# A change to a kernel

A Trainium2 kernel in raw Bass. Each change is traced through the code before it is run; then its result is given, and at the end why.

## The inputs

From the reference program:

~~~python
kernel_name = 'mk_recurrent_d2_jaxref_r8_bc4d9f'
~~~

The reference program's inputs, by name, type and shape:

~~~text
L0_attn_x: float32 [16, 256, 128]
L0_attn_gamma: float32 [128]
L0_attn_w_q: float32 [128, 1024]
L0_attn_w_kv: float32 [128, 2048]
L0_attn_null_kv: float32 [16, 4, 64]
L0_attn_q_scale: float32 [64]
L0_attn_k_scale: float32 [64]
L0_attn_w_out: float32 [1024, 128]
L0_ffn_gate_W: float32 [128, 8]
L0_ffn_gate_b: float32 [8]
L0_ffn_W1: float32 [8, 128, 512]
L0_ffn_b1: float32 [8, 512]
L0_ffn_W2: float32 [8, 512, 128]
L0_ffn_b2: float32 [8, 128]
L1_attn_Wq: float32 [128, 128]
L1_attn_Wk: float32 [128, 128]
L1_attn_Wv: float32 [128, 128]
L1_attn_Wfc: float32 [128, 128]
L1_attn_bfc: float32 [128]
L1_attn_gamma: float32 [128]
L1_attn_beta: float32 [128]
L1_ffn_Wg: float32 [128, 8]
L1_ffn_W1: float32 [8, 128, 512]
L1_ffn_b1: float32 [8, 512]
L1_ffn_W2: float32 [8, 512, 128]
L1_ffn_b2: float32 [8, 128]
~~~

## The kernel

This version passes the check below. Parts that the changes do not touch are left out, as marked.

~~~python
import concourse.bass as bass
from concourse import mybir
from contextlib import ExitStack
F32, I32 = mybir.dt.float32, mybir.dt.int32
ACT, ALU, AX = mybir.ActivationFunctionType, mybir.AluOpType, mybir.AxisListType
NB, N, D = 16, 256, 128
P = 128
T = NB * N
NT = T // P
H, DH = 16, 64
HC = H // 2
NNULL = 2
E, DFF = 8, 512
FC = DFF // P
BLK = 256
# ... lines 16 to 21 stand in the diff
RSQRT_MAGIC = float(0x5F3759DF)
NTHR = T // BLK
C_ID, C_TRI, C_NB, C_M1, C_W8, C_RS, C_THR, C_JJ = 0, 128, 256, 320, 576, 584, 840, 856
C_END = C_JJ + (NBLK1 + 1)
GROUPS = [(0, [8 * (g // 2) + g % 2 + 2 * k for k in range(4)]) for g in range(4)] + \
         [(1, [4 * (g // 2) + g % 2 + 2 * k for k in range(2)]) for g in range(8)]
NG = len(GROUPS)
NU, NQ = 12, 8
def proj_order(with_next):
    uses = []
    for g in range(NG):
        if with_next and g < NU // 2:
            uses += [("unit", 2 * g), ("unit", 2 * g + 1)]
# ... lines 35 to 43 left out
def block_kernel(nc, a):
    xe = nc.dram_tensor("expert_rows", (NBLK1 * BLK, D), F32).ap()
    ye = nc.dram_tensor("expert_out", (NBLK1 * BLK, D), F32).ap()
# ... lines 47 to 49 left out
    with ctx:
# ... lines 51 to 54 left out
        bank = [ctx.enter_context(nc.psum_tensor(f"bank{i}", [P, 512], F32)) for i in range(8)]
        RING, SBANK, OBANK, MISC, TRB = bank[0:2], bank[2:4], bank[4:6], bank[6], bank[7]
        const = sb("const", [P, C_END])
        ident, tri = const[:, C_ID:C_ID + P], const[:, C_TRI:C_TRI + P]
# ... lines 59 to 61 left out
        XN = sb("XN", [P, NT, D])
# ... lines 63 to 76 left out
        owner = sb("owner", [1, NBLK1 + 1], I32)
# ... lines 78 to 80 left out
        def take(n, rows=P):
            at[0] += n
            assert at[0] <= ARENA, at[0]
            return arena[0:rows, at[0] - n:at[0]]
# ... lines 85 to 107 left out
        nm = take(32)
        den = take(32)
        ntmp = take(64)
        pn = take(64)
        rden = take(32)
        pnT = take(P, 2 * H)
        nkp = take(P, 2 * H)
        attn_end = at[0]
        XN2 = raw_flat = arena[:, 0:NT * D].rearrange("p (t n) -> p t n", t=NT)
        XNT = arena[:, NT * D:2 * NT * D]
        zeros = arena[:, 2 * NT * D:2 * NT * D + 512]
        at[0] = 0
# ... lines 120 to 129 stand in the diff
        wq1, wk1, wv1, wfc = (take(D) for _ in range(4))
        xa1 = take(2 * N).rearrange("p (i n) -> p i n", i=2)
        qk1 = take(2 * 2 * N).rearrange("p (i n) -> p i n", i=2)
        v1 = take(3 * N).rearrange("p (i n) -> p i n", i=3)
        s1b = take(2 * 384).rearrange("p (i n) -> p i n", i=2)
        p1b = take(2 * 384).rearrange("p (i n) -> p i n", i=2)
        pt1 = take(384)
        nm1, den1, rd1 = (take(4) for _ in range(3))
        LG, EQ, M1, M2, R1, R2 = (take(256) for _ in range(6))
        TOT, INC = take(512), take(512)
        MX, KM, MX2, PZ = (take(32) for _ in range(4))
        CNT = take(64)
        CMP = take(320)
        route_end = at[0]
        LG0 = arena[:, route0_at:route0_at + 3400]
        S = {n: sem(n) for n in (
            "const_in", "x_in0", "x_in1", "gate_in", "gate1_in", "w_in", "zero_done", "xe_zero", "ones_ready", "c15_ready", "dve_step",
            "xn_ready", "xn2_ready", "tok_T", "tok_evac", "tok2_T", "tok2_evac", "logits_full", "mask_ready",
            "rank_full", "nk_ready", "nk_full", "nk_evac", "slots_ready", "scattered",
# ... lines 149 to 155 stand in the diff
            "fc_full", "attn1_done", "gate_exp", "out_ready", "out_done", "wexp")}
        class Chain:
            def __init__(self, eng, s):
                self.eng, self.s, self.n = eng, s, 0
            def __call__(self, ins):
                ins.then_inc(self.s, 1)
                self.n += 1
                self.eng.wait_ge(self.s, self.n)
        def ring_pos(with_next):
            return {u: i for i, u in enumerate(proj_order(with_next))}
        def ring_use(b, use, with_next=True):
            if isinstance(b, int) and b == -1:
                return use[1] if use[0] == "unit" else NU + use[1]
            return RING_START + b * RING_STEP + ring_pos(with_next)[use]
        def ring_bank(use, with_next=True, start=False):
# ... lines 171 to 173 left out
        def pairs(eng, first, last, body):
            n = (last - first + 1) // 2
            if n > 0:
                with eng.Fori(0, n) as i:
                    body(i * 2 + first, first % 2)
                    body(i * 2 + (first + 1), (first + 1) % 2)
            if (last - first + 1) % 2:
                body(last, last % 2)
        def rsqrt(eng, link, out, x, t1, t2, seed=True):
            if seed:
                link(eng.tensor_scalar(t1.bitcast(I32), x.bitcast(I32), 1, None, ALU.logical_shift_right))
                link(eng.tensor_scalar(out.bitcast(I32), t1.bitcast(I32), -1.0, RSQRT_MAGIC, ALU.mult, ALU.add))
            for _ in range(3):
                link(eng.tensor_tensor(t1, out, out, ALU.mult))
                link(eng.tensor_tensor(t2, t1, x, ALU.mult))
                link(eng.tensor_scalar(t1, t2, -0.5, 1.5, ALU.mult, ALU.add))
                link(eng.tensor_tensor(out, out, t1, ALU.mult))
        def layer_norm(v, link, src, dst, i0, n, done):
            for i in range(i0, i0 + n):
                ins = v.bn_stats(ST6[:, i], src[:, i])
# ... lines 194 to 198 left out
            link(v.tensor_scalar(VE[:, s], MV[:, s, 1], EPS, None, ALU.add))
            rsqrt(v, link, RSTD[:, s], VE[:, s], T1[:, s], T2[:, s])
            for i in range(i0, i0 + n):
                v.tensor_scalar(dst[:, i], src[:, i], MV[:, i, 0:1], RSTD[:, i:i + 1],
                                ALU.subtract, ALU.mult).then_inc(done, 1)
        def route(v, link, layer, mem, M1, M2):
            LG, EQ, R1, R2, TOT, INC, MX, KM, MX2, PZ, CNT, CMP = mem
            c = lambda lo, n: const[:, lo:lo + n]
            te = lambda x: x.rearrange("p (t e) -> p t e", e=E)
            et = lambda x: x.rearrange("p (e t) -> p e t", e=E)
            w8 = c(C_W8, E).unsqueeze(1).to_broadcast([P, NT, E])
            up = lambda x: x.unsqueeze(2).to_broadcast([P, NT, E])
            nch = 1 + layer
            def first_max(M, lg, mx):
                link(v.tensor_reduce(mx, te(lg), AX.X, ALU.max))
                link(v.tensor_tensor(te(EQ), te(lg), up(mx), ALU.is_equal))
                link(v.tensor_tensor(te(EQ), te(EQ), w8, ALU.mult))
                link(v.tensor_reduce(KM, te(EQ), AX.X, ALU.max))
                v.tensor_tensor(te(M), te(EQ), up(KM), ALU.is_equal).then_inc(S["mask_ready"], 1)
            base = 0 if layer == 0 else 1
            first_max(M1, LG, MX)
            if layer:
                v.wait_ge(S["mask_ready"], base + 1)
                link(v.scalar_tensor_tensor(out=R2, in0=M1, scalar=3.0 * NEG, in1=LG, op0=ALU.mult, op1=ALU.add))
                first_max(M2, R2, MX2)
                link(v.tensor_tensor(te(R1), te(LG), up(MX), ALU.subtract))
                v.tensor_copy(R2, R1).then_inc(S["gate_exp"], 1)
                v.wait_ge(S["wexp"], 1)
                link(v.tensor_reduce(PZ, te(R1), AX.X, ALU.add))
                link(v.reciprocal(KM, PZ))
                link(v.tensor_tensor(te(R1), te(R1), up(KM), ALU.mult))
                link(v.tensor_tensor(EQ, R1, M1, ALU.mult))
                link(v.tensor_reduce(G1W, te(EQ), AX.X, ALU.add))
                v.wait_ge(S["mask_ready"], base + 2)
                link(v.tensor_tensor(EQ, R1, M2, ALU.mult))
                link(v.tensor_reduce(G2W, te(EQ), AX.X, ALU.add))
                link(v.scalar_tensor_tensor(out=PZ, in0=G1W, scalar=1e-9, in1=G2W, op0=ALU.add, op1=ALU.add))
# ... lines 236 to 238 left out
            v.wait_ge(S["rank_full"], layer + 1)
            for k in range(nch):
                tot, inc = TOT[:, 256 * k:256 * k + 256], INC[:, 256 * k:256 * k + 256]
                link(v.tensor_copy(et(tot), te(SBANK[1][:, 256 * k:256 * k + 256]).rearrange("p t e -> p e t")))
                link(v.tensor_tensor_scan(inc, c(C_RS, 256), tot, 0.0, ALU.mult, ALU.add))
# ... lines 244 to 246 left out
            if layer:
                inc = INC[:, 256:512]
                link(v.tensor_tensor(et(inc), et(inc), CNT[:, 0:8].unsqueeze(2).to_broadcast([P, E, NT]), ALU.add))
                cnt = CNT[:, 16:24]
                link(v.tensor_tensor(cnt, CNT[:, 0:8], CNT[:, 8:16], ALU.add))
                link(v.tensor_scalar(cnt, cnt, float(CAP), None, ALU.min))
            cm = CMP[:, 0:E * NTHR].rearrange("p (e k) -> p e k", e=E)
            link(v.tensor_tensor(cm, cnt.unsqueeze(2).to_broadcast([P, E, NTHR]),
                                 c(C_THR, NTHR).unsqueeze(1).to_broadcast([P, E, NTHR]), ALU.is_gt))
            nblk, bend, bst = CNT[:, 24:32], CNT[:, 32:40], CNT[:, 40:48]
            link(v.tensor_reduce(nblk, cm, AX.X, ALU.add))
            link(v.tensor_tensor_scan(bend, ones[:, 0:E], nblk, 0.0, ALU.mult, ALU.add))
            link(v.tensor_tensor(bst, bend, nblk, ALU.subtract))
            link(v.tensor_scalar(bst, bst, float(BLK), None, ALU.mult))
            nj = NBLK1 + 1
            cj = CMP[0:1, 0:nj * E].rearrange("p (j e) -> p j e", e=E)
            link(v.tensor_tensor(cj, const[0:1, C_JJ:C_JJ + nj].unsqueeze(2).to_broadcast([1, nj, E]),
                                 bend[0:1].unsqueeze(1).to_broadcast([1, nj, E]), ALU.is_ge))
            link(v.tensor_reduce(EQ[0:1, 0:nj], cj, AX.X, ALU.add))
            link(v.tensor_scalar(EQ[0:1, 0:nj], EQ[0:1, 0:nj], float(E - 1), None, ALU.min))
            link(v.tensor_copy(owner[:, :], EQ[0:1, 0:nj]))
            for k in range(nch):
                M = (M1, M2)[k]
                inc = INC[:, 256 * k:256 * k + 256]
                link(v.tensor_tensor(te(R1), te(SBANK[0][:, 256 * k:256 * k + 256]),
                                     et(inc).rearrange("p e t -> p t e"), ALU.add))
                link(v.tensor_tensor(EQ, R1, M, ALU.mult))
                link(v.tensor_reduce(PZ, te(EQ), AX.X, ALU.add))
                link(v.tensor_tensor(te(EQ), te(M), bst.unsqueeze(1).to_broadcast([P, NT, E]), ALU.mult))
                link(v.tensor_reduce(KM, te(EQ), AX.X, ALU.add))
                link(v.tensor_tensor(KM, KM, PZ, ALU.add))
                if layer:
                    link(v.tensor_scalar(MX, PZ, float(CAP), None, ALU.is_lt))
                    W = (G1W, G2W)[k]
                    link(v.tensor_tensor(W, W, MX, ALU.mult))
                    link(v.tensor_scalar(MX, MX, -BIG, BIG, ALU.mult, ALU.add))
                    link(v.tensor_tensor(KM, KM, MX, ALU.add))
                v.tensor_copy(slots[:, k, :], KM).then_inc(S["slots_ready"], 1)
        def scatter_rows(pool, layer):
            pool.wait_ge(S["slots_ready"], (1, 3)[layer])
            for k in range(1 + layer):
                for i in range(NT):
                    pool.indirect_dma_start(
                        xe[:, :], bass.IndirectOffsetOnAxis(ap=slots[:, k, i:i + 1], axis=0), XN[:, i, :], None,
# ... lines 291 to 421 stand in the diff
                LG0[:, 2432:2496], LG0[:, 2496:2816]]
        mem1 = [LG, EQ, R1, R2, TOT, INC, MX, KM, MX2, PZ, CNT, CMP]
        RB = lambda b: bass.ds(b * N, N)
        block = ctx.enter_context(nc.Block())
        @block.sync
        def _(sp):
            sp.dma_start(const[:, :], a["const"]).then_inc(S["const_in"], 16)
            for h in range(2):
                s = slice(h * NT // 2, (h + 1) * NT // 2)
                sp.dma_start(RS_[:, s], x_v[:, s]).then_inc(S[f"x_in{h}"], 16)
            sp.dma_start(gateb, a["L0_ffn_gate_b"].unsqueeze(0).to_broadcast([P, E])).then_inc(S["gate_in"], 16)
            sp.dma_start(gamma0, a["L0_attn_gamma"].unsqueeze(1)).then_inc(S["gate_in"], 16)
            sp.dma_start(gw0, a["L0_ffn_gate_W"]).then_inc(S["gate_in"], 16)
            for h in range(2):
                sp.dma_start(qscale[64 * h:64 * h + 64], a["L0_attn_q_scale"].unsqueeze(1)).then_inc(S["w_in"], 16)
                sp.dma_start(kscale[64 * h:64 * h + 64], a["L0_attn_k_scale"].unsqueeze(1)).then_inc(S["w_in"], 16)
# ... lines 438 to 444 left out
            sp.dma_start(xe.rearrange("(p r) d -> p (r d)", p=P).rearrange("p (r c) -> p r c", c=512 if (NBLK1 * 2 * D) % 512 == 0 else 256),
                         zeros[:, 0:(512 if (NBLK1 * 2 * D) % 512 == 0 else 256)].unsqueeze(1).to_broadcast(
                             [P, NBLK1 * 2 * D // (512 if (NBLK1 * 2 * D) % 512 == 0 else 256), (512 if (NBLK1 * 2 * D) % 512 == 0 else 256)])).then_inc(S["xe_zero"], 16)
# ... lines 448 to 458 left out
            pairs(sp, 0, 2 * m - 1, attn_step)
# ... lines 460 to 466 left out
            sp.dma_start(gamma1, a["L1_attn_gamma"].unsqueeze(1)).then_inc(S["l1w_in"], 16)
            sp.dma_start(beta1, a["L1_attn_beta"].unsqueeze(1)).then_inc(S["l1w_in"], 16)
            sp.dma_start(bfc, a["L1_attn_bfc"].unsqueeze(0).to_broadcast([P, D])).then_inc(S["l1w_in"], 16)
            sp.dma_start(gw1, a["L1_ffn_Wg"]).then_inc(S["gate1_in"], 16)
            ffn_sync(sp, 0, NBLK0, 0)
# ... lines 472 to 479 left out
            pairs(sp, 0, NB - 3, attn1_step)
            sp.wait_ge(S["scattered"], 16 * 3 * NT)
            ffn_sync(sp, 1, NBLK1, NBLK0)
# ... lines 483 to 489 left out
        def _(pool):
# ... lines 491 to 494 left out
            def square(a_, i, p_use, first):
# ... lines 496 to 501 left out
            def unit_len(a_, t):
                pool.wait_ge(S["seed_done"], a_ * 2 + (t + 1))
                y, n = rn[:, t], 0
                for _ in range(3):
                    for out, i0, i1, op in ((nw1, y, y, ALU.mult), (nw2, nw1, xh[:, t], ALU.mult),
                                            (nw1, nw2, c15, ALU.add), (y, y, nw1, ALU.mult)):
# ... lines 508 to 510 left out
            def normalise(a_, t):
                for k in range(4):
                    pool.tensor_tensor(qkn[:, t, 512 * k:512 * k + 512].rearrange("p (h d) -> p h d", d=DH),
                                       raw[:, t, 512 * k:512 * k + 512].rearrange("p (h d) -> p h d", d=DH),
                                       rn[:, t, 8 * k:8 * k + 8].unsqueeze(2).to_broadcast([P, 8, DH]),
                                       ALU.mult).then_inc(S["qn_done"], 1)
            def lengths(a_, use):
                for i in range(6):
                    square(a_, i, use(i), False)
                unit_len(a_, 0)
                normalise(a_, 0)
                for i in range(6, 8):
                    square(a_, i, use(i), False)
                unit_len(a_, 1)
                normalise(a_, 1)
            lengths(0, lambda i: ring_use(-1, ("unit", i)))
            pool.wait_ge(S["xe_zero"], 16)
            scatter_rows(pool, 0)
# ... lines 529 to 544 stand in the diff
            def gate_logits(layer, first, gw, XT):
                def logits(g):
                    pe.wait_ge(S["tok_evac"], first + g + 1)
                    for i in range(4 * g, 4 * g + 4):
                        mm = pe.matmul(MISC[:, E * i:E * i + E], XT[:, P * i:P * i + P], gw, start=True, stop=True)
                    return mm
                for g in range(NT // 4):
                    pe.wait_ge(S["xn_ready"], layer * NT + 4 * g + 4)
                    if g >= 2:
                        pe.wait_ge(S["tok_evac"], first + g - 1)
                    for i in range(4):
                        mm = pe.transpose(RING[g % 2][:, P * i:P * i + P], XN[:, 4 * g + i, :], ident)
                    mm.then_inc(S["tok_T"], 1)
                    if layer == 0:
# ... lines 559 to 561 left out
                        for i in range(4):
                            mm = pe.transpose(OBANK[g % 2][:, P * i:P * i + P], XN2[:, 4 * g + i, :], ident)
                        mm.then_inc(S["tok2_T"], 1)
# ... lines 565 to 567 left out
            def ranks(layer, M1, M2):
                pe.wait_ge(S["mask_ready"], (1, 3)[layer])
                for k, M in enumerate((M1, M2)[:1 + layer]):
                    pe.matmul(SBANK[0][:, 256 * k:256 * k + 256], tri, M, start=True, stop=True)
                    mm = pe.matmul(SBANK[1][:, 256 * k:256 * k + 256], ones[:, :], M, start=True, stop=True)
                mm.then_inc(S["rank_full"], 1)
# ... lines 574 to 578 left out
            pe.transpose(TRB[:, 0:2 * H], nkp, ident[0:2 * H, 0:2 * H]).then_inc(S["nk_full"], 1)
            ranks(0, M1_0, None)
            pe.wait_ge(S["tok2_evac"], NT // 4)
            def unit(a_, p, u, use, b_):
                t, k = UNITS[u]
                if not (isinstance(b_, int) and b_ == -1 and u < 2):
# ... lines 585 to 587 left out
            def turn_qk(a_, s, use, b_):
# ... lines 589 to 591 left out
                for c in range(4):
                    mm = pe.transpose(RING[use][:, P * c:P * c + P], qkn[:, t, 512 * k + P * c:512 * k + P * c + P],
                                      ident)
                mm.then_inc(S["ring_full"], 1)
            def scores(b, p, g):
                t, heads = GROUPS[g]
                n = P * (t + 1)
                for k, h in enumerate(heads):
                    r = 64 * (h % 2)
                    mm = pe.matmul(SBANK[g % 2][:, n * k:n * k + n], qT[r:r + 64, p, h // 2, t * P:(t + 1) * P],
                                   kT[r:r + 64, p, h // 2, 0:n], start=True, stop=True)
                mm.then_inc(S["s_full"], 1)
            def head_start(b, p, b_, with_next_prev=True):
                pe.wait_ge(S["ring_evac"], ring_use(b_, ("qk", NQ - 1)) + 1)
                for t in range(2):
                    for c in range(HC):
                        mm = pe.matmul(MISC[:, 32 * t + 4 * c:32 * t + 4 * c + 4], qT[:, p, c, t * P:(t + 1) * P],
                                       nkT[:, 4 * c:4 * c + 4], start=True, stop=True)
                mm.then_inc(S["sn_full"], 1)
                scores(b, p, 0)
                scores(b, p, 1)
            def turn_p(b, g):
                pe.wait_ge(S["exp_done"], b * NG + (g + 1))
                for k in range(4):
                    mm = pe.transpose(TRB[:, P * k:P * k + P], Pb[:, g % 2, P * k:P * k + P], ident)
                mm.then_inc(S["pt_full"], 1)
# ... lines 618 to 626 left out
            def turn_null(b, t):
                pe.wait_ge(S["pn_done"], b * 2 + (t + 1))
                pe.transpose(MISC[0:2 * H, 0:P], pn[:, 32 * t:32 * t + 32], ident).then_inc(S["pnT_full"], 1)
            def weigh_null(b, t):
                pe.wait_ge(S["pnT_evac"], b * 2 + (t + 1))
                for o in range(2):
                    mm = pe.matmul(OBANK[o][:, :], pnT, nvb[:, 512 * o:512 * o + 512], start=False, stop=True,
                                   skip_group_check=True)
                mm.then_inc(S["o_full"], 1)
            def turn_o(b, t, wn):
                pe.wait_ge(S["on_done"], b * 2 + (t + 1))
                for o in range(2):
                    pe.wait_ge(S["ring_evac"], ring_use(b, ("out", t, o), wn) - 1)
                    for c in range(4):
                        mm = pe.transpose(RING[ring_bank(("out", t, o), wn)][:, P * c:P * c + P],
                                          On[:, 512 * o + P * c:512 * o + P * c + P], ident)
                    mm.then_inc(S["ring_full"], 1)
            def project(b, t, wn):
                pe.wait_ge(S["ring_evac"], ring_use(b, ("out", t, 1), wn) + 1)
                for c in range(HC):
                    mm = pe.matmul(MISC[:, 0:D], OnT[:, c], wo0[:, c], start=(c == 0), stop=(c == HC - 1))
                mm.then_inc(S["y_full"], 1)
            def step(b, p, wn=True):
                for g in range(NG):
                    if g + 2 < NG:
                        pe.wait_ge(S["ttr_done"], b * NG + (g + 1))
                        scores(b, p, g + 2)
                    if wn and g < NU // 2:
                        for u in (2 * g, 2 * g + 1):
                            if u == 0:
                                pe.wait_ge(S[f"xa_in{1 - p}"], xa_count(p))
                            unit(b + 1, 1 - p, u, ring_bank(("unit", u)), b)
                    if g == 4:
                        turn_null(b, 0)
                    if g == 5:
                        pe.wait_ge(S["on_done"], b * 2 + 1)
                    if g:
                        weigh(b, p, g - 1)
                    if g == 4:
                        weigh_null(b, 0)
                    if g == 6:
                        turn_o(b, 0, wn)
                    if g == 7:
                        pe.wait_ge(S["sn_full"], b + 1)
                        project(b, 0, wn)
                    if wn and g in QK_SLOTS:
                        for s in QK_SLOTS[g]:
                            turn_qk(b + 1, s, ring_bank(("qk", s)), b)
                    turn_p(b, g)
                turn_null(b, 1)
                weigh(b, p, NG - 1)
                weigh_null(b, 1)
                if wn:
                    head_start(b + 1, 1 - p, b)
                    pe.wait_ge(S["sn_step"], (b + 1) * 2 + 1)
                turn_o(b, 1, wn)
                project(b, 1, wn)
# ... lines 684 to 694 left out
            with pe.Fori(0, (NB - 2) // 2) as i:
                xa_loop["i"] = i
                step(i * 2, 0)
                step(i * 2 + 1, 1)
            for b in range(NB - 2, NB):
                xa_loop["i"] = b // 2
                step(b, b % 2, wn=b + 1 < NB)
            pe.wait_ge(S["y_evac"], 2 * NB)
            ffn_tensor(pe, NBLK0, 0, loads0)
            pe.wait_ge(S["gate1_in"], 16)
            pe.wait_ge(S["ye_evac"], NBLK0)
# ... lines 706 to 708 left out
            QK, VB, SC, PT, OB = bank[0], bank[1], bank[4], bank[5], bank[6]
            def qkv1(b, p, n):
# ... lines 711 to 713 left out
                for t in range(2):
                    mm = pe.matmul(VB[:, t * D:(t + 1) * D], xa1[:, p, t * P:(t + 1) * P], wv1, start=True, stop=True)
                mm.then_inc(S["qkv1_full"], 1)
# ... lines 717 to 721 left out
            def weigh1(b, p):
                pe.wait_ge(S["exp1_done"], b + 1)
                for k in range(3):
                    mm = pe.transpose(PT[:, P * k:P * k + P], p1b[:, p, P * k:P * k + P], ident)
                mm.then_inc(S["pt1_full"], 1)
                pe.wait_ge(S["pt1_evac"], b + 1)
                for t, k, j in ((0, 0, 0), (1, 1, 0), (1, 2, 1)):
                    mm = pe.matmul(OB[:, t * D:(t + 1) * D], pt1[:, P * k:P * k + P],
                                   v1[:, p, j * D:(j + 1) * D], start=(j == 0), stop=(j == t))
                mm.then_inc(S["o1_full"], 1)
            def step1(b, p, i, more=2):
                if more >= 2:
# ... lines 734 to 736 left out
                if more >= 1:
# ... lines 738 to 746 left out
            with pe.Fori(0, (NB - 2) // 2) as i:
                step1(i * 2, 0, i)
                step1(i * 2 + 1, 1, i)
            for b in range(NB - 2, NB):
                step1(b, b % 2, b // 2, more=NB - 1 - b)
            def fc(g):
# ... lines 753 to 755 left out
                for i in range(4):
                    mm = pe.matmul(bank[6 + g % 2][:, P * i:P * i + P], XN1T[:, 512 * g + P * i:512 * g + P * i + P], wfc,
                                   start=True, stop=True)
                mm.then_inc(S["fc_full"], 1)
            pe.wait_ge(S["o1_done"], NB)
            for g in range(NT // 4):
# ... lines 762 to 764 left out
                for i in range(4):
                    mm = pe.transpose(bank[4 + g % 2][:, P * i:P * i + P], AO[:, 4 * g + i, :], ident)
                mm.then_inc(S["ao_T"], 1)
# ... lines 768 to 771 left out
            ffn_tensor(pe, NBLK1, NBLK0, loads1)
        @block.scalar
        def _(act):
# ... lines 775 to 777 left out
            def ring_out(kind, n, use, bnk, a_=None, p=None):
                act.wait_ge(S["ring_full"], use + 1)
                src = RING[bnk]
                if kind == "unit":
                    t, k = UNITS[n]
                    dst = raw[:, t, 512 * k:512 * k + 512] if k < 4 else Vt[:, p, t, 512 * (k - 4):512 * (k - 3)]
                    ins = act.activation(dst, src[:, :], ACT.Copy)
                elif kind == "qk":
                    t, k = n // 4, n % 4
                    s4 = src[:, :].rearrange("p (c n) -> p c n", c=4)
# ... lines 788 to 791 left out
                else:
                    ins = act.activation(OnT[:, 4 * n:4 * n + 4], src[:, :].rearrange("p (c n) -> p c n", c=4), ACT.Copy)
                ins.then_inc(S["ring_evac"], 1)
            def probs(b, g):
# ... lines 796 to 798 left out
                for k, h in enumerate(heads):
                    ins = act.activation(Pb[:, g % 2, n * k:n * k + n], Sb[:, g % 2, n * k:n * k + n], ACT.Exp,
                                         bias=nm_t(t, h), scale=-1.0,
# ... lines 802 to 810 left out
            def step(b, p, wn=True):
                for g in range(NG):
                    probs(b, g)
                    if wn and g < NU // 2:
                        for u in (2 * g, 2 * g + 1):
                            ring_out("unit", u, ring_use(b, ("unit", u)), ring_bank(("unit", u)), p=1 - p)
                    if g == 3:
                        null_probs(b, 0)
                    if g == 6:
                        for o in range(2):
                            ring_out("out", o, ring_use(b, ("out", 0, o), wn), ring_bank(("out", 0, o), wn))
                    if wn and g in QK_SLOTS:
                        for s in QK_SLOTS[g]:
                            ring_out("qk", s, ring_use(b, ("qk", s)), ring_bank(("qk", s)), p=1 - p)
                null_probs(b, 1)
                for o in range(2):
                    ring_out("out", o, ring_use(b, ("out", 1, o), wn), ring_bank(("out", 1, o), wn))
# ... lines 828 to 832 left out
            pairs(act, 0, NB - 3, step)
            step(NB - 2, 0)
            step(NB - 1, 1, wn=False)
            ffn_scalar(act, NBLK0, 0, loads0)
# ... lines 837 to 850 left out
            def exp1(b, p):
                act.wait_ge(S["ttr1_done"], b + 1)
                act.activation(p1b[:, p, 0:P], s1b[:, p, 0:P], ACT.Exp, bias=nm1[:, 2 * p:2 * p + 1], scale=-1.0,
                               accum_out=den1[:, 2 * p:2 * p + 1])
                act.activation(p1b[:, p, P:P + N], s1b[:, p, P:P + N], ACT.Exp, bias=nm1[:, 2 * p + 1:2 * p + 2], scale=-1.0,
                               accum_out=den1[:, 2 * p + 1:2 * p + 2]).then_inc(S["exp1_done"], 1)
            def step1(b, p, more=True):
                if more:
# ... lines 859 to 863 left out
            pairs(act, 0, NB - 3, step1)
            for b in range(NB - 2, NB):
                step1(b, b % 2, more=False)
            for g in range(NT // 4):
                act.wait_ge(S["ao_T"], g + 1)
                act.activation(XN1T[:, 512 * g:512 * g + 512], bank[4 + g % 2][:, :], ACT.Identity, bias=beta1,
                               scale=gamma1).then_inc(S["ao_evac"], 1)
            ffn_scalar(act, NBLK1, NBLK0, loads1)
# ... lines 872 to 876 left out
        def _(v):
# ... lines 878 to 894 left out
            link(v.tensor_reduce(VE[0:R, 0:1], LG0[0:R, 3000:3128], AX.X, ALU.add))
# ... lines 896 to 901 left out
            link(v.tensor_tensor(mem0[0].rearrange("p (t e) -> p t e", e=E),
                                 MISC[:, 0:256].rearrange("p (t e) -> p t e", e=E),
                                 gateb.unsqueeze(1).to_broadcast([P, NT, E]), ALU.add))
            v.wait_ge(S["ones_ready"], 1)
            route(v, link, 0, mem0, M1_0, None)
            def sums(a_, i):
                t, k = UNITS[i]
                v.wait_ge(S["sq_done"], a_ * NQ + (i + 1))
                v.tensor_reduce(ss[:, t, 8 * k:8 * k + 8], sq[:, i % 2].rearrange("p (h d) -> p h d", d=DH),
                                AX.X, ALU.add).then_inc(S["ss_done"], 1)
                if k == 3:
# ... lines 913 to 919 left out
                    v.tensor_scalar(rn[:, t].bitcast(I32), rn[:, t].bitcast(I32), -1.0, RSQRT_MAGIC,
                                    ALU.mult, ALU.add).then_inc(S["seed_done"], 1)
            DEN_STEP = 8
            def seed_count(a_, t, k):
                if isinstance(a_, int) and a_ == 0:
                    return 2 * t + k + 1
                return (a_ - 1) * DEN_STEP + (4 + 2 * t + k + 1)
            def den_count(b, t, k, wn):
                base = 4 + 4 if wn else 4
                return b * DEN_STEP + (base + 2 * t + k + 1)
# ... lines 930 to 936 left out
            def rows_max(b, g):
# ... lines 938 to 941 left out
                for k, h in enumerate(heads):
                    ins = v.tensor_tensor_reduce(out=Sb[:, g % 2, n * k:n * k + n], in0=SBANK[g % 2][:, n * k:n * k + n],
                                                 in1=alibi[:, h, N - n:N], scale=-1.0,
                                                 scalar=nmn[:, 16 * t + h:16 * t + h + 1], op0=ALU.add, op1=ALU.min,
                                                 accum_out=nm[:, 16 * t + h:16 * t + h + 1])
                ins.then_inc(S["ttr_done"], 1)
            def null_sub(b, t):
                v.wait_ge(S["ttr_done"], b * NG + (4 if t == 0 else NG))
                v.tensor_tensor(ntmp[:, 32 * t:32 * t + 32].rearrange("p (h n) -> p h n", n=2),
                                nm[:, 16 * t:16 * t + 16].unsqueeze(2).to_broadcast([P, H, 2]),
                                nsn[:, 32 * t:32 * t + 32].rearrange("p (h n) -> p h n", n=2),
                                ALU.subtract).then_inc(S["nsub_done"], 1)
            def denominators(b, t, wn):
                v.wait_ge(S["pn_done"], b * 2 + (t + 1))
                d = rden[:, 16 * t:16 * t + 16]
                v.tensor_reduce(d, pn[:, 32 * t:32 * t + 32].rearrange("p (h n) -> p h n", n=2), AX.X, ALU.add)\
# ... lines 958 to 960 left out
                v.tensor_tensor(d, d, den[:, 16 * t:16 * t + 16], ALU.add).then_inc(S["den_step"], 1)
# ... lines 962 to 966 left out
            def out_norm(b, t):
                v.wait_ge(S["o_full"], b * 2 + (t + 1))
                v.wait_ge(S["rd1_done"], b * 2 + (t + 1))
                for o in range(2):
                    ins = v.tensor_tensor(On[:, 512 * o:512 * o + 512].rearrange("p (h d) -> p h d", d=DH),
                                          OBANK[o][:, :].rearrange("p (h d) -> p h d", d=DH),
                                          rden[:, 16 * t + 8 * o:16 * t + 8 * o + 8].unsqueeze(2).to_broadcast([P, 8, DH]),
                                          ALU.mult)
                ins.then_inc(S["on_done"], 1)
            def y_out(b, t):
                v.wait_ge(S["y_full"], b * 2 + (t + 1))
                v.tensor_copy(RS_[:, bass.ds(b * 2 + t, 1), :].rearrange("p t d -> p (t d)"), MISC[:, 0:D])\
                 .then_inc(S["y_evac"], 1)
            def step(b, p, wn=True):
                for g in range(NG):
                    if g + 1 < NG:
                        rows_max(b, g + 1)
                    if g == 2:
                        null_sub(b, 0)
                    if g == NG - 2:
                        null_sub(b, 1)
                    if wn and 1 <= g <= 4:
                        sums(b + 1, 2 * g - 2)
                        sums(b + 1, 2 * g - 1)
                    if g == 5:
                        denominators(b, 0, wn)
                        out_norm(b, 0)
                    v.wait_ge(S["pt_full"], b * NG + (g + 1))
                    v.tensor_copy(PTb[:, g % 2, :], TRB[:, :]).then_inc(S["pt_evac"], 1)
                    if g == 3:
                        null_turned(b, 0)
                    if g == 8:
                        y_out(b, 0)
                null_turned(b, 1)
                denominators(b, 1, wn)
                out_norm(b, 1)
                if wn:
                    null_scores(b + 1)
                    rows_max(b + 1, 0)
                y_out(b, 1)
# ... lines 1007 to 1010 left out
            pairs(v, 0, NB - 3, step)
            step(NB - 2, 0)
            step(NB - 1, 1, wn=False)
            ffn_vector(v, NBLK0, 0, loads0)
# ... lines 1015 to 1017 left out
            def combine(q, done):
# ... lines 1019 to 1021 left out
                return v.tensor_tensor(xr[:, s], xr[:, s], RS_[:, s], ALU.add)
# ... lines 1023 to 1034 left out
            def rows_max1(b, p):
                v.wait_ge(S["s1_full"], b + 1)
                v.sem_inc(S["scores_seen"], 1)
                v.tensor_tensor_reduce(out=s1b[:, p, 0:P], in0=bank[4][:, 0:P], in1=mask1[:, P:2 * P], scale=-SCL,
                                       scalar=-NEG, op0=ALU.add, op1=ALU.min, accum_out=nm1[:, 2 * p:2 * p + 1])
                v.tensor_tensor_reduce(out=s1b[:, p, P:P + N], in0=bank[4][:, P:P + N], in1=mask1[:, :], scale=-SCL,
                                       scalar=-NEG, op0=ALU.add, op1=ALU.min, accum_out=nm1[:, 2 * p + 1:2 * p + 2])\
                 .then_inc(S["ttr1_done"], 1)
            def residual(b, p, i3):
# ... lines 1044 to 1047 left out
                for t in range(2):
                    ins = v.scalar_tensor_tensor(out=AO[:, bass.ds(b * 2 + t, 1), :].rearrange("p t d -> p (t d)"),
                                                 in0=bank[6][:, t * D:(t + 1) * D], scalar=rd1[:, 2 * p + t:2 * p + t + 1],
                                                 in1=v1[:, i3, t * D:(t + 1) * D], op0=ALU.mult, op1=ALU.add)
                ins.then_inc(S["o1_done"], 1)
            def step1(b, p, more=2):
                if more >= 1:
# ... lines 1055 to 1058 left out
                if more >= 2:
# ... lines 1060 to 1064 left out
            pairs(v, 0, NB - 3, step1)
            for b in range(NB - 2, NB):
                step1(b, b % 2, more=NB - 1 - b)
# ... lines 1068 to 1070 left out
            for g in range(NT // 4):
                v.wait_ge(S["fc_full"], g + 1)
                v.tensor_tensor(RS_[:, 4 * g:4 * g + 4, :], bank[6 + g % 2][:, :].rearrange("p (t d) -> p t d", d=D),
                                bfc.unsqueeze(1).to_broadcast([P, 4, D]), ALU.add).then_inc(S["attn1_done"], 1)
            ffn_vector(v, NBLK1, NBLK0, loads1)
            for q in range(8):
# ... lines 1077 to 1080 left out
                for i in range(4 * q, 4 * q + 4):
                    ins = v.scalar_tensor_tensor(out=GA[:, 0, i], in0=GA[:, 1, i], scalar=G2W[:, i:i + 1],
                                                 in1=GA[:, 0, i], op0=ALU.mult, op1=ALU.add)
# ... lines 1084 to 1087 left out
def constants(np):
    c = np.zeros((P, C_END), np.float32)
    p = np.arange(P)
    c[:, C_ID:C_ID + P] = np.eye(P)
    c[:, C_TRI:C_TRI + P] = p[:, None] < p[None, :]
    start = 2.0 ** (-2.0 ** (-(np.log2(H) - 3.0)))
    slopes = np.array([start * start ** i for i in range(H)], np.float32)
# ... lines 1095 to 1098 left out
    diag = np.where(p[None, :] > p[:, None], NEG, 0.0)
    c[:, C_M1 + P:C_M1 + 2 * P] = diag
    c[:, C_W8:C_W8 + E] = E - np.arange(E)
    c[:, C_RS:C_RS + E * NT] = np.arange(E * NT) % NT != 0
    c[:, C_THR:C_THR + NTHR] = BLK * np.arange(NTHR)
    c[:, C_JJ:C_JJ + NBLK1 + 1] = np.arange(NBLK1 + 1)
    alibi = np.zeros((P, H, N), np.float32)
    dist = (p[:, None] - p[None, :]).astype(np.float32)
    for h in range(H):
        alibi[:, h, 0:P] = -(dist + P) * slopes[h]
        alibi[:, h, P:N] = np.where(dist < 0, np.float32(NEG), -dist * slopes[h])
    return c, alibi
_INS = ['L0_attn_x', 'L0_attn_gamma', 'L0_attn_w_q', 'L0_attn_w_kv', 'L0_attn_q_scale', 'L0_attn_k_scale',
        'L0_attn_w_out', 'L0_ffn_gate_W', 'L0_ffn_gate_b', 'L1_attn_Wq', 'L1_attn_Wk', 'L1_attn_Wv', 'L1_attn_Wfc',
        'L1_attn_bfc', 'L1_attn_gamma', 'L1_attn_beta', 'L1_ffn_Wg']
def kernel(**inputs):
    import numpy as np
    import concourse.bacc as _bacc
    from concourse import mybir as _mybir
    from concourse.bass_utils import run_bass_kernel_spmd as _run
    given = {n: np.ascontiguousarray(inputs[n]) for n in _INS}
    nkv = np.asarray(inputs['L0_attn_null_kv']).reshape(H, NNULL, 2, DH)
    nkp = np.zeros((2 * H, P), np.float32)
    nvb = np.zeros((2 * H, H * DH), np.float32)
    for h in range(H):
        nkp[2 * h:2 * h + 2, DH * (h % 2):DH * (h % 2) + DH] = nkv[h, :, 0]
# ... lines 1125 to 1134 stand in the diff
    arrays, a = {}, {}
    for name, x in given.items():
        arrays[f"in_{name}"] = x
        a[name] = nc.dram_tensor(f"in_{name}", x.shape, _mybir.dt.from_np(x.dtype), kind="ExternalInput").ap()
    a["out"] = nc.dram_tensor("out_0", (NB, N, D), _mybir.dt.float32, kind="ExternalOutput").ap()
    block_kernel(nc, a)
    r = _run(nc, [arrays], core_ids=[0])
    return r.results[0]["out_0"]
~~~

## The check

Each version is built for the chip and then run in the instruction-level simulator with its race detector on. The run must end, and the outputs must be finite and agree with the reference within bounds. A version can fail by a data race, a semaphore race, a deadlock, NaN or inf, wrong values, a read of memory that it has not written, or a refusal by the build. The simulator fills memory that was never written with NaN and refuses most reads of bytes that still belong to an earlier tile.

## Change 1, to the kernel above

~~~diff
--- before.py
+++ after.py
@@ -16,6 +16,9 @@
 CAP = 2 * 2 * T // E
 NBLK0 = (T + E * (BLK - 1)) // BLK
 NBLK1 = (2 * T + E * (BLK - 1)) // BLK
+NBUF = 4
+WCOLS = 2 * DFF + FC
+LOADS = 3 * 16
 EPS = 1e-5
 NEG = -1e30
 BIG = float(1 << 20)
@@ -120,10 +123,9 @@
         GA = take(2 * NT * D).rearrange("p (k t n) -> p k t n", k=2, t=NT)
         XN1T = take(NT * D)
         AO = take(NT * D).rearrange("p (t n) -> p t n", t=NT)
-        w1b = take(2 * DFF).rearrange("p (i n) -> p i n", i=2)
-        w2b = take(2 * (DFF + FC)).rearrange("p (i n) -> p i n", i=2)
-        b2b = take(2 * D).rearrange("p (i n) -> p i n", i=2)
-        xb = take(2 * 2 * D).rearrange("p (i t n) -> p i t n", i=2, t=2)
+        wb = take(NBUF * WCOLS).rearrange("p (i n) -> p i n", i=NBUF)
+        b2b = take(NBUF * D).rearrange("p (i n) -> p i n", i=NBUF)
+        xb = take(NBUF * 2 * D).rearrange("p (i t n) -> p i t n", i=NBUF, t=2)
         xbT = take(2 * BLK).rearrange("p (i n) -> p i n", i=2)
         hT = take(2 * FC * BLK).rearrange("p (i n) -> p i n", i=2)
         yb = take(2 * 2 * D).rearrange("p (i n) -> p i n", i=2)
@@ -149,7 +151,7 @@
             "xa_in0", "xa_in1", "ring_full", "ring_evac", "sq_done", "ss_done", "seed_done", "newton", "qn_done",
             "sn_full", "s_full", "scores_seen", "ttr_done", "sn_step", "exp_done", "nsub_done", "pn_done", "den_step", "pt_full",
             "pt_evac", "pnT_full", "pnT_evac", "o_full", "on_done", "y_full", "y_evac",
-            "xb_in0", "xb_in1", "w1_in0", "w1_in1", "w2_in0", "w2_in1", "xT_full", "xT_evac", "h_full", "gelu_done",
+            *[f"block_in{q}" for q in range(NBUF)], "xT_full", "xT_evac", "h_full", "gelu_done",
             "ye_full", "ye_evac", "stored0", "stored1", *[f"gathered{q}" for q in range(8)], "silu_done", "x_back", "x1_ready",
             "l1w_in", "qkv1_full", "qk1_evac", "v1_evac", "s1_full", "ttr1_done", "exp1_done", "pt1_full",
             "pt1_evac", "o1_full", "rd1_done", "o1_done", "xa1_in0", "xa1_in1", "ao_ready", "ao_T", "ao_evac",
@@ -291,131 +293,120 @@
                         bounds_check=NBLK1 * BLK - 1, oob_is_err=False).then_inc(S["scattered"], 16)
         def gather_rows(pool, layer):
             rows = (NBLK0, NBLK1)[layer] * BLK
-            for k in range(1 + layer):
-                for i in range(NT):
+            for i in range(NT):
+                for k in range(1 + layer):
                     pool.indirect_dma_start(
                         GA[:, k, i, :], None, ye[0:rows, :], bass.IndirectOffsetOnAxis(ap=slots[:, k, i:i + 1], axis=0),
                         bounds_check=rows - 1, oob_is_err=False).then_inc(S[f"gathered{i // 4}"], 16)
+        def quads(eng, first, last, body):
+            n = (last - first + 1) // NBUF
+            if n > 0:
+                with eng.Fori(0, n) as i:
+                    for q in range(NBUF):
+                        body(i * NBUF + (first + q), q, i + first // NBUF)
+            for j in range(first + n * NBUF, last + 1):
+                body(j, j % NBUF, j // NBUF)
         def ffn_sync(sp, layer, nblk, base):
-            W1, W2P, B2 = a[f"w1_{layer}"], a[f"w2p_{layer}"], a[f"b2_{layer}"]
-            def own(j):
-                return sp.value_load(owner[0:1, bass.ds(j, 1)], min_val=0, max_val=E - 1)
-            def load_x(j, p):
+            W, B2 = a[f"wp_{layer}"], a[f"b2_{layer}"]
+            def load_block(j, q):
+                e = sp.value_load(owner[0:1, bass.ds(j, 1)], min_val=0, max_val=E - 1)
                 src = xe[bass.ds(j * BLK, BLK), :].rearrange("(t p) d -> p t d", p=P)
-                sp.dma_start(xb[:, p], src).then_inc(S[f"xb_in{p}"], 16)
-            def load_w1(e, p):
-                sp.dma_start(w1b[:, p], W1[bass.ds(e, 1)].rearrange("e p n -> p (e n)")).then_inc(S[f"w1_in{p}"], 16)
-            def load_w2(e, p):
-                sp.dma_start(w2b[:, p], W2P[bass.ds(e, 1)].rearrange("e p n -> p (e n)")).then_inc(S[f"w2_in{p}"], 16)
-                sp.dma_start(b2b[:, p], B2[bass.ds(e, 1)].to_broadcast([P, D])).then_inc(S[f"w2_in{p}"], 16)
-            def step(j, p, w2=True, xw=True):
-                if w2:
-                    e = own(j + 2)
-                    sp.wait_ge(S["ye_evac"], j + (base + 1))
-                    load_w2(e, p)
-                else:
-                    sp.wait_ge(S["ye_evac"], j + (base + 1))
+                sp.dma_start(xb[:, q], src).then_inc(S[f"block_in{q}"], 16)
+                sp.dma_start(wb[:, q], W[bass.ds(e, 1)].rearrange("e p n -> p (e n)")).then_inc(S[f"block_in{q}"], 16)
+                sp.dma_start(b2b[:, q], B2[bass.ds(e, 1)].to_broadcast([P, D])).then_inc(S[f"block_in{q}"], 16)
+            def step(j, q, more=True):
+                p = q % 2
+                sp.wait_ge(S["ye_evac"], j + (base + 1))
                 dst = ye[bass.ds(j * BLK, BLK), :].rearrange("(t p) d -> p t d", p=P)
                 sp.dma_start(dst, yb[:, p].rearrange("p (t d) -> p t d", t=2)).then_inc(S[f"stored{p}"], 16)
-                if xw:
-                    q = 1 - p
-                    e = own(j + 3)
-                    sp.wait_ge(S["h_full"], j + (base + 2))
-                    load_x(j + 3, q)
-                    load_w1(e, q)
-            for j in (0, 1):
-                e = own(j)
-                load_x(j, j)
-                load_w1(e, j)
-                load_w2(e, j)
-            sp.wait_ge(S["h_full"], base + 1)
-            load_x(2, 0)
-            load_w1(own(2), 0)
-            m = (nblk - 3) // 2
-            pairs(sp, 0, 2 * m - 1, step)
-            for j in range(2 * m, nblk):
-                step(j, j % 2, w2=j + 2 < nblk, xw=j + 3 < nblk)
-        def ffn_tensor(pe, nblk, base, l0):
+                if more:
+                    load_block(j + NBUF, q)
+            for j in range(NBUF):
+                load_block(j, j)
+            m = (nblk - NBUF) // NBUF * NBUF
+            quads(sp, 0, m - 1, lambda j, q, i: step(j, q))
+            for j in range(m, nblk):
+                step(j, j % NBUF, more=j + NBUF < nblk)
+        def ffn_tensor(pe, nblk, base, counts):
             XT, HB, YB = bank[0:2], bank[2:6], bank[6:8]
-            def turn(j, p, i):
-                pe.wait_ge(S[f"xb_in{p}"], (i + (l0[p] + 1)) * 16)
+            def turn(j, q, i):
+                pe.wait_ge(S[f"block_in{q}"], (i + (counts[q] + 1)) * LOADS)
                 for t in range(2):
-                    mm = pe.transpose(XT[p][:, t * P:(t + 1) * P], xb[:, p, t, :], ident)
+                    mm = pe.transpose(XT[q % 2][:, t * P:(t + 1) * P], xb[:, q, t, :], ident)
                 mm.then_inc(S["xT_full"], 1)
-            def up(j, p, i):
+            def up(j, q):
                 pe.wait_ge(S["xT_evac"], j + (base + 1))
-                pe.wait_ge(S[f"w1_in{p}"], (i + (l0[p] + 1)) * 16)
                 for c in range(FC):
-                    mm = pe.matmul(HB[2 * p + c // 2][:, (c % 2) * BLK:(c % 2 + 1) * BLK],
-                                   w1b[:, p, c * P:(c + 1) * P], xbT[:, p, :], start=True, stop=True)
+                    mm = pe.matmul(HB[2 * (q % 2) + c // 2][:, (c % 2) * BLK:(c % 2 + 1) * BLK],
+                                   wb[:, q, c * P:(c + 1) * P], xbT[:, q % 2, :], start=True, stop=True)
                 mm.then_inc(S["h_full"], 1)
-            def down(j, p, i):
+            def down(j, q):
+                p = q % 2
                 pe.wait_ge(S["gelu_done"], j + (base + 1))
-                pe.wait_ge(S[f"w2_in{p}"], (i + (l0[p] + 1)) * 32)
+                if base or not isinstance(j, int) or j >= 2:
+                    pe.wait_ge(S["ye_evac"], j + (base - 1))
                 for t in range(2):
                     for c in range(FC):
                         mm = pe.matmul(YB[p][:, t * D:(t + 1) * D], hT[:, p, c * BLK + t * P:c * BLK + (t + 1) * P],
-                                       w2b[:, p, c * D:(c + 1) * D], start=(c == 0), stop=(c == FC - 1))
+                                       wb[:, q, DFF + c * D:DFF + (c + 1) * D], start=(c == 0), stop=(c == FC - 1))
                 mm.then_inc(S["ye_full"], 1)
-            def step(j, p, i, more=2):
+            def step(j, q, i, more=2):
                 if more >= 2:
-                    turn(j + 2, p, i + 1)
+                    turn(j + 2, (q + 2) % NBUF, i + (q + 2) // NBUF)
                 if more >= 1:
-                    up(j + 1, 1 - p, i + p)
-                down(j, p, i)
+                    up(j + 1, (q + 1) % NBUF)
+                down(j, q)
             turn(0, 0, 0)
             turn(1, 1, 0)
-            up(0, 0, 0)
-            m = (nblk - 2) // 2
-            with pe.Fori(0, m) as i:
-                step(i * 2, 0, i)
-                step(i * 2 + 1, 1, i)
-            for j in range(2 * m, nblk):
-                step(j, j % 2, j // 2, more=min(2, nblk - 1 - j))
-        def ffn_scalar(act, nblk, base, l0):
+            up(0, 0)
+            for j in range(NBUF):
+                step(j, j, 0)
+            m = (nblk - 2) // NBUF * NBUF
+            quads(pe, NBUF, m - 1, step)
+            for j in range(m, nblk):
+                step(j, j % NBUF, j // NBUF, more=min(2, nblk - 1 - j))
+        def ffn_scalar(act, nblk, base, counts):
             HB = bank[2:6]
-            def gelu(j, p, i):
+            def gelu(j, q, i):
+                p = q % 2
                 act.wait_ge(S["h_full"], j + (base + 1))
-                act.wait_ge(S[f"w2_in{p}"], (i + (l0[p] + 1)) * 32)
+                act.wait_ge(S[f"block_in{q}"], (i + (counts[q] + 1)) * LOADS)
                 for c in range(FC):
                     ins = act.activation(hT[:, p, c * BLK:(c + 1) * BLK], HB[2 * p + c // 2][:, (c % 2) * BLK:(c % 2 + 1) * BLK],
-                                         ACT.Gelu, bias=w2b[:, p, DFF + c:DFF + c + 1])
+                                         ACT.Gelu, bias=wb[:, q, 2 * DFF + c:2 * DFF + c + 1])
                 ins.then_inc(S["gelu_done"], 1)
-            m = nblk // 2
-            with act.Fori(0, m) as i:
-                gelu(i * 2, 0, i)
-                gelu(i * 2 + 1, 1, i)
-            for j in range(2 * m, nblk):
-                gelu(j, j % 2, j // 2)
-        def ffn_vector(v, nblk, base, l0):
+            quads(act, 0, nblk - 1, gelu)
+        def ffn_vector(v, nblk, base, counts):
             XT, YB = bank[0:2], bank[6:8]
+            before = (base + 1) // 2, base // 2
             def evac_x(j, p):
                 v.wait_ge(S["xT_full"], j + (base + 1))
                 v.tensor_copy(xbT[:, p, :], XT[p][:, 0:BLK]).then_inc(S["xT_evac"], 1)
-            def add_b2(j, p, i, room=True):
+            def add_b2(j, q, i):
+                p = q % 2
                 v.wait_ge(S["ye_full"], j + (base + 1))
-                v.wait_ge(S[f"w2_in{p}"], (i + (l0[p] + 1)) * 32)
-                if room:
-                    v.wait_ge(S[f"stored{p}"], (i + l0[p]) * 16)
+                v.wait_ge(S[f"block_in{q}"], (i + (counts[q] + 1)) * LOADS)
+                if not isinstance(j, int) or j >= 2 or base:
+                    v.wait_ge(S[f"stored{p}"], (i * 2 + (q // 2 + before[p])) * 16)
                 v.tensor_tensor(yb[:, p, :].rearrange("p (t d) -> p t d", t=2),
                                 YB[p][:, 0:2 * D].rearrange("p (t d) -> p t d", t=2),
-                                b2b[:, p].unsqueeze(1).to_broadcast([P, 2, D]), ALU.add).then_inc(S["ye_evac"], 1)
+                                b2b[:, q].unsqueeze(1).to_broadcast([P, 2, D]), ALU.add).then_inc(S["ye_evac"], 1)
+            def step(j, q, i, more=True):
+                if more:
+                    evac_x(j + 2, q % 2)
+                add_b2(j, q, i)
             evac_x(0, 0)
             evac_x(1, 1)
-            for j in (0, 1):
-                evac_x(j + 2, j)
-                add_b2(j, j, 0, room=l0[j] > 0)
-            m = (nblk - 4) // 2
-            with v.Fori(0, m) as i:
-                for p in (0, 1):
-                    evac_x(i * 2 + (p + 4), p)
-                    add_b2(i * 2 + (p + 2), p, i + 1)
-            for j in range(2 * m + 2, nblk):
-                if j + 2 < nblk:
-                    evac_x(j + 2, j % 2)
-                add_b2(j, j % 2, j // 2)
-        loads0 = (0, 0)
-        loads1 = ((NBLK0 + 1) // 2, NBLK0 // 2)
+            for j in range(NBUF):
+                step(j, j, 0)
+            m = (nblk - 2) // NBUF * NBUF
+            quads(v, NBUF, m - 1, step)
+            for j in range(m, nblk):
+                step(j, j % NBUF, j // NBUF, more=j + 2 < nblk)
+        loads0 = (0,) * NBUF
+        loads1 = tuple((NBLK0 + NBUF - 1 - q) // NBUF for q in range(NBUF))
+        def stores(layer):
+            return (NBLK0 + 1) // 2 + layer * ((NBLK1 + 1) // 2), NBLK0 // 2 + layer * (NBLK1 // 2)
         M1_0 = LG0[:, 256 * 2:256 * 3]
         mem0 = [LG0[:, 0:256], LG0[:, 256:512], LG0[:, 768:1024], LG0[:, 1024:1280], LG0[:, 1280:1792],
                 LG0[:, 1792:2304], LG0[:, 2304:2336], LG0[:, 2336:2368], LG0[:, 2368:2400], LG0[:, 2400:2432],
@@ -529,16 +520,16 @@
             def step(b, p):
                 lengths(b + 1, lambda i: ring_use(b, ("unit", i)))
             pairs(pool, 0, NB - 2, step)
-            pool.wait_ge(S["stored0"], 16 * loads1[0])
-            pool.wait_ge(S["stored1"], 16 * loads1[1])
+            for p in range(2):
+                pool.wait_ge(S[f"stored{p}"], 16 * stores(0)[p])
             gather_rows(pool, 0)
             scatter_rows(pool, 1)
             pool.wait_ge(S["silu_done"], 8)
             pool.wait_ge(S["x1_ready"], 8)
             pool.memset(GA[:, :, :, :].rearrange("p k t n -> p (k t n)"), 0.0).then_inc(S["zero_done"], 1)
             pool.wait_ge(S["zero_done"], 2)
-            pool.wait_ge(S["stored0"], 16 * (loads1[0] + (NBLK1 + 1) // 2))
-            pool.wait_ge(S["stored1"], 16 * (loads1[1] + NBLK1 // 2))
+            for p in range(2):
+                pool.wait_ge(S[f"stored{p}"], 16 * stores(1)[p])
             gather_rows(pool, 1)
         @block.tensor
         def _(pe):
@@ -1125,10 +1116,9 @@
         nvb[2 * h:2 * h + 2, DH * h:DH * h + DH] = nkv[h, :, 1]
     given["nkp"], given["nvb"] = nkp, nvb
     for l in range(2):
-        given[f"w1_{l}"] = np.ascontiguousarray(inputs[f'L{l}_ffn_W1'])
         w2 = np.asarray(inputs[f'L{l}_ffn_W2']).reshape(E, FC, P, D).transpose(0, 2, 1, 3).reshape(E, P, DFF)
         b1 = np.asarray(inputs[f'L{l}_ffn_b1']).reshape(E, FC, P).transpose(0, 2, 1)
-        given[f"w2p_{l}"] = np.ascontiguousarray(np.concatenate([w2, b1], axis=2))
+        given[f"wp_{l}"] = np.ascontiguousarray(np.concatenate([np.asarray(inputs[f'L{l}_ffn_W1']), w2, b1], axis=2))
         given[f"b2_{l}"] = np.ascontiguousarray(inputs[f'L{l}_ffn_b2'])
     given["const"], given["alibi"] = constants(np)
     nc = _bacc.Bacc("TRN2", target_bir_lowering=False, num_devices=1)
~~~

### Trace

1. Hunks in order.
 - Constants: NBUF=4, WCOLS=2*512+4=1028, LOADS=48.
 - Arena: `w1b`, `w2b`, two-deep `b2b` and `xb` become four-deep `wb`, `b2b`, `xb`; later takes shift.
 - Semaphores: six load names become `block_in0..3`.
 - `gather_rows`: loops swapped, `gathered{i//4}`.
 - New `quads`; `ffn_sync`, `ffn_tensor`, `ffn_scalar`, `ffn_vector` rewritten (banks 0-1 XT, 2-5 HB, 6-7 YB); `loads0/1`, `stores`.
 - Pool: waits on `stored0/1` go through `stores`.
 - Host: `wp_{l}` replaces `w1_{l}` and `w2p_{l}`.

2. Constants. T=4096, NT=32. NBLK0=(4096+2040)//256=23, NBLK1=10232//256=39. The base of layer 1 is 23.

3. Space. Old buffers: 1024+1032+256+512=2824 words. New: 4112+512+1024=5648, so growth is 11296 bytes per partition. The routing end becomes 25104 after `yb` plus 7820, 32924 words or 131696 bytes. `ARENA` is in lines left out; the attention layout shares the arena and cannot be totalled here. The assert in `take` would report an excess, and nothing printed shows one.

4. Do the larger load targets hit live attention data? The first SP loads stand where the old ones did, after `attn_step`; the waits at 460-466 are left out. `xbT`, `hT` and `yb` are written only downstream of PE's `pe.wait_ge(S["y_evac"], 2 * NB)`. The printed lines expose no conflict, and the old loads also began at word 16384 of the same arena.

5. Host packing against reads. `wp` concatenates W1 (512 columns), w2 (512) and b1 (4) on axis 2: 1028 columns, equal to WCOLS. `up` reads `wb[:, q, c*P:...]` in 0..511, `down` reads DFF+c*D in 512..1023, and the bias reads 2*DFF+c in 1024..1027. All match. The DMA has the old source form, `"e p n -> p (e n)"` with e=1.

6. Do 48 increments prove three landed DMAs? `load_block` issues three DMAs, each +16, on `block_in{q}`. The Trainium skill's DMA page warns that two DMAs sharing a semaphore can fill a partial count. Here the wait is for the whole group's total. The next group on q starts only after `sp.wait_ge(S["ye_evac"], j + (base + 1))`, and `add_b2(j)` itself waits for the full 48 before it raises `ye_evac`. No later increment can fill an earlier count. Closed.

7. Load counts. Layer 0: slots 0,1,2 get 6 blocks (0..20, 1..21, 2..22), slot 3 gets 5. `loads1` gives 26//4=6, 25//4=6, 24//4=6, 23//4=5. Layer 1 block 0 waits on `block_in0` >= 7*48, block 3 on `block_in3` >= 6*48. Correct.

8. SP loop, nblk=23: blocks 0..3 load first; m=19//4*4=16, so j=0..15 loads 4..19; j=16,17,18 load 20,21,22; j=19..22 store only. For nblk=39: m=32, loads to 35, then 36..38. Every block is loaded once, and j%4=q because 4 divides the starts. `owner` index stays at or below 38 of 40 entries. The layer 1 loads stand after `scattered` >= 16*96.

9. Slot reuse. Could `load_block(j+4)` overwrite `wb`, `xb` or `b2b` while block j reads them? `ye_evac` for j follows `ye_full` from `down(j)`, which follows `gelu_done`, `h_full` and `xT_evac`. So the transpose, both matmul sets, the bias read and the `b2b` read are complete. Closed.

10. PE loop, nblk=23: j=0..3 static, m=21//4*4=20, `quads(pe, 4, 19)` runs four trips with i+1, then j=20..22. At j=3, `turn(5, 1, 0+1)` waits 2*48 on `block_in1`. At j=19, i=4: `turn(21, 1, 5)` waits 6*48. At j=20: `turn(22, 2, 5)`, `up(21)`. At j=21 only `up(22)`; at 22 only `down`. For 39, m=36 and 36..38 remain. `up` and `down` dropped their weight waits, yet `turn(j)` earlier on the same queue waited for all three DMAs.

11. The old `w2_in` wait in `down` also ordered YB reuse. The replacement is `pe.wait_ge(S["ye_evac"], j + (base - 1))`. For j=2 in layer 0 it needs 1, block 0 evacuated; for j=20 it needs 19, block 18; in layer 1, j=0 needs 22 and j=1 needs 23. Bank 6+p is free in each case.

12. Other two-deep buffers. `hT[p]`: `gelu(j)` follows `h_full(j)`, and `up(j)` is issued after `down(j-2)`. The TensorE page states that MATMULs complete in program order, so the old readers are finished. `xbT[p]`: `evac_x(j+2)` waits for `turn(j+2)`, issued after `up(j)`. HB: `up(j)` follows `down(j-2)`, which waited for `gelu_done` of j-2. XT: `turn(j+2)` follows `up(j)`, which waited for `xT_evac` of j.

13. Vector and Scalar. `add_b2(j)` needs j//2 earlier stores of its parity: i*2+q//2 equals j//2. `before`=(12, 11) at base 23, matching layer 0's evens and odds. j=2 needs 16 on `stored0`; j=22 needs 11*16; layer 1 j=0 needs 12*16. Store j on that parity needs `ye_evac` j, so counts cannot be prefilled. Vector steps 0..3, 4..19, 20..22 with `evac_x` only while j+2<23. Gelu: five trips cover 0..19, then 20..22 with i=5.

14. Cycle? At steady j, PE `turn(j+2)` needs a load issued after `ye_evac` of j-2; `down(j)` needs the same count. Vector reaches `add_b2(j-2)` after `evac_x(j)`, fed by `turn(j)` at PE step j-2. Its store wait needs block j-4 stored. Every dependency points to an earlier step or to work earlier in the same step, so no cycle forms.

15. Gathers. Layer 0 order is unchanged; in layer 1 each `gathered{q}` still gets eight DMAs with the same destinations, issued earlier for low q. The consumers' waits (lines 1077-1080) are left out; totals per q are unchanged. `stores(0)`=(12, 11) and `stores(1)`=(32, 30) equal the old sums.

16. Forecast. Nothing followed to a failure. The riskiest new access is the YB write in `down`, stripped of its load wait; `pe.wait_ge(S["ye_evac"], j + (base - 1))` closes it. Remaining doubt is arena size and left-out uses of removed names. The version is expected to pass.

Verdict before the run: it passes the check (chance of passing: 88 in 100).

### Result

The version passed the check.

## Why change 1 passed

A near version failed with a data race:

~~~text
PsumBankConflict: PSUM bank conflict (core 0): PE WRITE(bank6) and the earlier DVE READ(bank6) both use PSUM bank 6, partitions 0-31, and nothing orders them: the earlier instruction is DVE instruction #2111 and engine PE is only synchronized with DVE instructions through #2110.
Prior Instruction I-6224 : DVE TensorTensor wait:S[stored0]>=160 out=[dt.float32@arena_set+24592:[[39000, 128], [1, 256]]] in=[dt.float32@bank6_set:[[512, 128], [1, 256]], dt.float32@arena_set+20496:[[39000, 128], [0, 2], [1, 128]]] op=AluOpType.add  update:S[ye_evac]++1
[cut]
~~~

From that version to this one:

~~~diff
--- before.py
+++ after.py
@@ -344,4 +344,6 @@
                 p = q % 2
                 pe.wait_ge(S["gelu_done"], j + (base + 1))
+                if base or not isinstance(j, int) or j >= 2:
+                    pe.wait_ge(S["ye_evac"], j + (base - 1))
                 for t in range(2):
                     for c in range(FC):
@@ -358,6 +360,8 @@
             turn(1, 1, 0)
             up(0, 0)
+            for j in range(NBUF):
+                step(j, j, 0)
             m = (nblk - 2) // NBUF * NBUF
-            quads(pe, 0, m - 1, step)
+            quads(pe, NBUF, m - 1, step)
             for j in range(m, nblk):
                 step(j, j % NBUF, j // NBUF, more=min(2, nblk - 1 - j))
~~~

The easiest place to break was PSUM reuse by `down`. The old load wait there covered weights loaded only after `ye_evac` of block j-2. Four-deep loads run further ahead, so that ordering goes.

The added `pe.wait_ge(S["ye_evac"], j + (base - 1))` restores it; the near version lacks it. Its message shows a DVE add with `S[stored0]>=160`, reading bank 6. In layer 0, `i * 2 + (q // 2 + before[p])` is 10 at j=20, with p=0 and q=0. The next PE writer of bank 6 is likely `down(22)`, the last block.

Earlier blocks were still covered. In step j, `up(j + 1)` waits for `evac_x(j+1)`, which Vector issues after `add_b2(j-2)`. For j=22, `more` is 0, so no `up` runs. PE's last knowledge is likely `evac_x(22)`, just ahead of `add_b2(20)` on Vector, which fits synchronisation through #2110 with the add at #2111. The wait needs 21 at j=22, so block 20 is evacuated.

The rule is in the message and the Trainium skill's PSUM page: two engines on one bank and quadrant must be ordered. The peeled steps give j=0 and 1 integer values so the guard can skip them; j=22 is already a static tail step.

On a chip. No chip run of this version is shown, and a pass in the simulator leaves that open.

The trace in hindsight. The forecast was right, and step 11 decided it by naming the YB wait. Its close, "Bank 6+p is free in each case", is right, but in layer 1 the named wait does not show it. There j=0 waits for 22, which covers blocks 0 to 21, while the last layer 0 block to use bank 6 was block 22, whose count is 23. PE's `pe.wait_ge(S["ye_evac"], NBLK0)`, printed before the second layer, covers it. The layer 1 attention then uses banks 6 and 7 again, up to `fc`; Vector's reads of them precede its layer 1 `evac_x(0)`, for which `up(0)` waits. Step 11 also did not find that only each layer's last block needs the wait.

The recounts in steps 7, 8, 10, 13 and 15 hold. Steps 3, 4 and 15 rested partly on left-out lines. The message's arena stride of 39000 is above the 32924 words summed in step 3, and the pass settles the arena doubt and the removed names.

To carry over. When loads get deeper but PSUM output stays two-deep, check which removed load wait also ordered bank reuse, and trace the last block, where the neighbouring steps' waits are absent.
